# A change to a kernel

A Trainium2 kernel in raw Bass. Each change is traced through the code before it is run; then its result is given, and at the end why.

## The inputs

From the reference program:

~~~python
kernel_name = 'mk_decoder_preln_d1_seqx_r4_5ef8a4'
~~~

The reference program's inputs, by name, type and shape:

~~~text
x: float32 [16, 256, 512]
ctx_2048: float32 [16, 256, 512]
L0_attn_wq: float32 [512, 512]
L0_attn_wk: float32 [32, 512]
L0_attn_wv: float32 [32, 512]
L0_attn_wo: float32 [512, 512]
L0_attn_k_compress_w: float32 [8, 32]
L0_attn_v_compress_w: float32 [8, 32]
L0_attn_k_decompress_w: float32 [32, 8]
L0_attn_v_decompress_w: float32 [32, 8]
L0_xattn_w: float32 [512]
L0_xattn_u: float32 [512]
L0_ffn_w_gate: float32 [2048, 512]
L0_ffn_w_up: float32 [2048, 512]
L0_ffn_w_down: float32 [512, 2048]
L0_ffn_ln_weight: float32 [2048]
~~~

## The kernel

This version passes the check below. Parts that the changes do not touch are left out, as marked.

~~~python
import numpy as np
import concourse.bass as bass
from concourse import mybir
from concourse.alu_op_type import AluOpType as ALU
fp32 = mybir.dt.float32
bf16 = mybir.dt.bfloat16
ACT = mybir.ActivationFunctionType
AX = mybir.AxisListType
B, S, D = 16, 256, 512
H, HD, MLA = 16, 32, 8
I = 2048
P = 128
NT = S // P
NC = D // P
NI = I // P
BLK = 64
NW = S // BLK - 1
QUAD = P // HD
OUTS = 7 * BLK
# ... lines 20 to 24 left out
class Event:
    def __init__(self, nc, name, per=1, unit=1):
        self.sem, self.per, self.unit = nc.alloc_semaphore(name), per, unit
    def at(self, b, k=None):
        return self.unit * (self.per * b + (self.per if k is None else k + 1))
def build(nc, a, out, k_scratch, v_scratch):
    def sb(name, shape, dt=fp32):
        return nc.alloc_sbuf_tensor(name, shape, dt)
    ident = sb("ident", [P, P])
# ... lines 34 to 36 left out
    ln_eps = sb("ln_eps", [P, 2 * NT])
    rms_eps = sb("rms_eps", [P, 1])
    spare = sb("spare", [P, 1])
    warm = sb("warm", [P, 1])
    sum_eps = sb("sum_eps", [P, 1])
    wq_sb = sb("wq_sb", [P, NC, D])
    wo_sb = sb("wo_sb", [P, NC, D])
    w_up_gate = sb("w_up_gate", [P, 2, NC, I], bf16)
    w_down = sb("w_down", [P, NI, D], bf16)
# ... lines 46 to 49 left out
    grow_tab = sb("grow_tab", [P, NT, D])
# ... lines 51 to 59 left out
    wide = sb("wide", [P, 3, NC * S])
    xT, q_cos, q_sin = [wide[:, k, :].rearrange("p (c s) -> p c s", c=NC) for k in range(3)]
    heads_T = q_cos
    q_swap = xT
    ctx_T = sb("ctx_T", [P, NC, S])
    VALUES, KEYS = slice(0, NW * HD), slice(NW * HD, NW * HD + S)
    kv_b = sb("kv_b", [P, NW * HD + 3 * S])
    v_q = kv_b[:, VALUES].rearrange("p (t e) -> p t e", t=NW)
    cos_q, sin_q = [kv_b[:, NW * HD + n * S:NW * HD + (n + 1) * S] for n in (1, 2)]
    LAST = NW
    v_win = sb("v_win", [P, NW + 1, HD])
    k_win = sb("k_win", [P, S])
    ALL, HI = 0, 1
    one_win = sb("one_win", [P, 2, HD])
    arena = sb("arena", [P, NW * H * P])
    prob = arena[:, :].rearrange("p (k h q) -> p k h q", k=NW, h=H)
    tok = wide[:, 1, :].rearrange("p (t d) -> p t d", t=NT)
    tok_f = wide[:, 2, :].rearrange("p (t d) -> p t d", t=NT)
    both = (0, 1)
    rows = sb("rows", [P, 3, NT, D])
    x_rows = [rows[:, k] for k in range(3)]
    sums = sb("sums", [P, 6 * NC * S])
    GG = sums[:, 0:2 * NC * S].rearrange("p (c n s) -> p c n s", c=NC, n=2)
    state = sums[:, 2 * NC * S:2 * NC * S + 2 * NC * (S + 1)].rearrange("p (c n s) -> p c n s", c=NC, n=2)
    DEN, NUM = 0, 1
    at_soft = 2 * NC * S + 2 * NC * (S + 1)
    soft = sums[:, at_soft:at_soft + NC * OUTS].rearrange("p (c q) -> p c q", c=NC)
    amax = sb("amax", [P, 2, NT])
    q_tok = sb("q_tok", [P, NT, D], bf16)
    qT = sb("qT", [P, NC, S], bf16)
# ... lines 90 to 95 left out
    hid_w = work[:, 0:NT * I].rearrange("p (t n) -> p t n", t=NT)
    hid_q = work[:, NT * I:NT * I + NT * I // 2].bitcast(bf16).rearrange("p (t n) -> p t n", t=NT)
    hid_T = work[:, NT * I + NT * I // 2:].bitcast(bf16).rearrange("p (t c s) -> p t c s", t=NT, c=NI)
# ... lines 99 to 107 stand in the diff
        cursor[0] += n
        return arena[0:rows, at:at + n]
# ... lines 110 to 120 stand in the diff
    mats = [a["wgT"].rearrange("(c p) n -> c p n", p=P), a["wuT"].rearrange("(c p) n -> c p n", p=P),
            a["wdT"].rearrange("(k c p) n -> k p c n", p=P, c=NI // NC)]
    tern_dst = [w_up_gate[:, 0, :, :], w_up_gate[:, 1, :, :],
                w_down[:, :, :].rearrange("p (k c) n -> p k (c n)", k=NC)]
    GATE, UP, DOWN = 0, 1, 2
# ... lines 126 to 132 stand in the diff
        return bank[k][:, :].rearrange("p (c s) -> p c s", c=c)
    sc = {n: wkv_s[:, k, :] for k, n in enumerate(("grow", "decay", "u", "bonus", "shift"))}
    PAIRS = B // 2
    TOK_BANK = (1, 7)
    def event(name, per=1, unit=1):
# ... lines 138 to 145 stand in the diff
    xT_loaded, ctx_loaded = [event(n, unit=16) for n in ("xT_loaded", "ctx_loaded")]
# ... lines 147 to 155 stand in the diff
    key_kv, key_roped, grow_made, grow_kept = [event(n) for n in ("key_kv", "key_roped", "grow_made", "grow_kept")]
    key_grown, key_raw, key_ext = event("key_grown", 2), event("key_raw", 2), event("key_ext", 2)
    w_summed, w_round, w_bound, w_tern = [
# ... lines 159 to 166 left out
    q_turned = [event(f"q_turned{k}", unit=32) for k in both]
# ... lines 168 to 170 left out
        event(n, NC) for n in ("den_made", "num_made", "logged", "inverted", "weighted")]
    normed, wo_made = event("normed", 3 * NC), event("wo_made", NT)
    x1_set, x1_bn, x1_mv, x1_var, x1_rstd, x1_norm = [
        event(n, k) for n, k in (("x1_set", NT), ("x1_bn", NT), ("x1_mv", NT), ("x1_var", 1), ("x1_rstd", 1),
                                 ("x1_norm", NT))]
# ... lines 176 to 178 left out
        event(n, 2) for n in ("den_logged", "den_inverted", "refined", "y_part", "y_set")]
    y_T, x2_set, x2_bn, x2_mv, x2_var, x2_rstd = [
        event(n, k) for n, k in (("y_T", NT), ("x2_set", NT), ("x2_bn", NT), ("x2_mv", NT), ("x2_var", 1),
                                 ("x2_rstd", 1))]
    f_norm, f_peak, f_deq, f_scale, f_square, f_scaled, f_quant = [
        event(n, k) for n, k in (("f_norm", NT), ("f_peak", 3), ("f_deq", 2), ("f_scale", 1), ("f_square", 2),
                                 ("f_scaled", NT), ("f_quant", NT))]
# ... lines 186 to 190 left out
                                      ("h_scaled", 1), ("h_quant", 1))]
    down_made, out_set = event("down_made", NT), event("out_set", NT)
    hid_turned = [[event(f"hid_turned{t}{k}", unit=16) for k in both] for t in range(NT)]
# ... lines 194 to 209 stand in the diff
                sy.dma_start(k_scratch[2 * j + u, :, S:].rearrange("e (n s) -> n e s", n=2),
                             rope_rows[j % 2][0:2 * HD, u, :]).then_inc(trig_stored[j % 2].sem, 16)
        def load_weights(m, k):
            if m:
                sy.wait_ge(w_tern[m - 1].sem, w_tern[m - 1].at(0, k))
            dst = w_chunk(m, k)
            sy.dma_start(dst.rearrange("p (c n) -> p c n", n=D) if m == DOWN else dst, mats[m][k]).then_inc(
# ... lines 217 to 223 stand in the diff
            sy.dma_start(x_rows[b % 3], a["x"][b].rearrange("(t p) d -> p t d", p=P)).then_inc(res_loaded[b % 2].sem, 16)
        def load_queries(b):
            if b:
                sy.wait_ge(rotated.sem, rotated.at(b - 1))
            sy.dma_start(xT, a["xT"][b].rearrange("(c p) s -> p c s", p=P)).then_inc(xT_loaded.sem, 16)
        def load_keys(b):
            if b:
                sy.wait_ge(k_set.sem, k_set.at(b - 1))
                sy.wait_ge(v_set.sem, v_set.at(b - 1))
                sy.wait_ge(roped.sem, roped.at(b - 1))
            pair = b // 2
            sy.wait_ge(kv_stored[pair % 2].sem, kv_stored[pair % 2].at(pair // 2))
            sy.wait_ge(trig_stored[pair % 2].sem, trig_stored[pair % 2].at(pair // 2))
            sy.dma_start(kv_b[:, NW * HD:], k_scratch[b].unsqueeze(0).to_broadcast([QUAD, HD, 3 * S])).then_inc(
                kv_loaded.sem, 16)
            windows = bass.AP(v_scratch.tensor, v_scratch[b].offset, [[HD, P], [BLK * HD, NW], [1, HD]])
            sy.dma_start(v_q, windows).then_inc(kv_loaded.sem, 16)
        def load_values(b):
            if b:
                sy.wait_ge(joined.sem, joined.at(b - 1))
            sy.dma_start(ctx_T[:, :, :], a["ctxT"][b].rearrange("(c p) s -> p c s", p=P)).then_inc(ctx_loaded.sem, 16)
        def turn_queries(b, k):
            sy.wait_ge(roped.sem, roped.at(b, 2 * k + 1))
            sy.wait_ge(q_made.sem, q_made.at(b))
            to, of = [x[:, 2 * k:2 * k + 2, :] for x in (q_swap, q_sin)]
            for n in both:
                sy.dma_start(to[n:P:2], of[1 - n:P:2]).then_inc(q_turned[k].sem, 16)
        def turn_tokens(w):
            sy.wait_ge(f_quant.sem, f_quant.at(w))
            if w:
                sy.wait_ge(up_made.sem, up_made.at(w - 1))
            for t in range(NT):
                sy.dma_start(qT[:, :, t * P:(t + 1) * P], q_tok[:, t, :], transpose=True).then_inc(tok_T.sem, 16)
        def turn_hidden(f, t, k):
            sy.wait_ge(h_quant.sem, h_quant.at(f, t))
            if f:
                sy.wait_ge(down_made.sem, down_made.at(f - 1, t))
            half = slice(k * NI // 2, (k + 1) * NI // 2)
            sy.dma_start(hid_T[:, t, half, :], hid_q[:, t, k * I // 2:(k + 1) * I // 2], transpose=True).then_inc(
                hid_turned[t][k].sem, 16)
        def store(f, t):
            sy.wait_ge(out_set.sem, out_set.at(f, t))
            sy.dma_start(out[f].rearrange("(t p) d -> t p d", p=P)[t], x_rows[f % 3][:, t, :]).then_inc(out_stored[t].sem, 16)
        def next_queries(b):
            if b + 1 < B:
                load_queries(b + 1)
        def next_keys(b):
            if b + 1 < B:
                load_keys(b + 1)
        def next_residual(b):
            if b + 1 < B:
                load_residual(b + 1)
# ... lines 276 to 296 stand in the diff
            do_att, do_wkv, do_ffn = b < B, 0 <= w < B, f >= 0
            if do_att:
# ... lines 299 to 324 left out
                next_residual(b)
        for t in range(NT):
# ... lines 327 to 350 stand in the diff
            if j:
                te.wait_ge(key_raw.sem, key_raw.at(j - 1))
            te.matmul(bank[6][0:HD, :], grown_by[:, 0:HD], roped.rearrange("p u s -> p (u s)"), start=True,
                      stop=True).then_inc(key_grown.sem, 1)
            by = grown_by.rearrange("p (g e) -> p g e", g=2)
            for u in both:
                for t in range(NT):
                    n = u * NT + t
                    at = n * 2 * HD
                    last = te.matmul(bank[TOK_BANK[j % 2]][:, at:at + 2 * HD].rearrange("p (g e) -> p g e", g=2),
                                     roped[:, u, t * P:(t + 1) * P], by, start=n == 0, stop=True,
                                     skip_group_check=True)
            last.then_inc(key_grown.sem, 1)
        def column_means(dst, weights, made):
            for c in range(NC):
                last = te.matmul(dst, ones_mean, weights[:, c, :], start=c == 0, stop=c == NC - 1)
# ... lines 367 to 385 stand in the diff
            te.wait_ge(xT_loaded.sem, xT_loaded.at(b))
            if b == 0:
                te.wait_ge(wq_centred.sem, wq_centred.at(0))
                te.wait_ge(key_raw.sem, key_raw.at(PAIRS - 2))
            if b:
                te.wait_ge(x1_set.sem, x1_set.at(b - 1, k))
            for n in (2 * k, 2 * k + 1):
                for c in range(NC):
                    last = te.matmul(in_bank(k, 2)[:, n % 2, :], wq_sb[:, c, n * P:(n + 1) * P], xT[:, c, :],
                                     start=c == 0, stop=c == NC - 1)
            last.then_inc(q_made.sem, 1)
        def scores(b, c):
            if c == 0:
                if b:
                    te.wait_ge(exp_set.sem, exp_set.at(b - 1))
                else:
                    te.wait_ge(key_rows.sem, key_rows.at(PAIRS - 1))
# ... lines 403 to 407 left out
            for n in range(NW):
                window = slice(n * BLK, n * BLK + P)
                for j in range(QUAD):
                    head = slice(j * HD, (j + 1) * HD)
                    last = te.matmul(bank[j][:, n * P:(n + 1) * P], k_win[head, window], q_cos[head, c, window],
                                     start=True, stop=True, skip_group_check=True)
                    if n == NW - 1:
                        last.then_inc(scored.sem, 1)
        def four_heads(b, c, k, by):
            for n in range(NW):
                for j in range(QUAD):
                    te.matmul(bank[k][j * HD:(j + 1) * HD, n * P:(n + 1) * P], by(n), prob[:, n, QUAD * c + j, :],
                              start=n == 0, stop=True, skip_group_check=True)
            for j in range(QUAD):
                last = te.matmul(bank[k][j * HD:(j + 1) * HD, NW * P:OUTS], by(LAST), prob[:, NW - 1, QUAD * c + j, BLK:],
                                 start=False, stop=True, skip_group_check=True)
            return last
# ... lines 425 to 431 left out
        def attention_out(b, t):
# ... lines 433 to 435 left out
            for c in range(NC):
                last = te.matmul(bank[t][:, :], heads_T[:, c, t * P:(t + 1) * P], wo_sb[:, c, :],
                                 start=c == 0, stop=c == NC - 1)
            last.then_inc(wo_made.sem, 1)
        def wkv_keys(b):
            if b:
                te.wait_ge(x2_set.sem, x2_set.at(b - 1))
            for t in range(NT):
                te.wait_ge(x1_key.sem, x1_key.at(b, t))
                for c in range(NC):
                    last = te.transpose(in_bank(2 + c // 2, 2)[:, c % 2, t * P:(t + 1) * P],
                                        tok[:, t, c * P:(c + 1) * P], ident[:, :])
            last.then_inc(key_T.sem, 1)
        def wkv_back(w, t):
# ... lines 450 to 452 left out
            for c in range(NC):
                last = te.transpose(in_bank(3 - t, NC)[:, c, :], GG[:, c, NUM, t * P:(t + 1) * P], ident[:, :])
            last.then_inc(y_T.sem, 1)
        def gate_up(f, t, n):
            cols = slice(n * FN, (n + 1) * FN)
            for m, made in ((0, gate_made), (1, up_made)):
# ... lines 459 to 470 left out
                for c in range(NC):
                    last = te.matmul(bank[4 + k % 4][:, :], qT[:, c, t * P:(t + 1) * P], w_up_gate[:, m, c, cols],
                                     start=c == 0, stop=c == NC - 1)
                last.then_inc(made.sem, 1)
        def down(f, t, k):
# ... lines 476 to 479 left out
            for c in range(k * NI // 2, (k + 1) * NI // 2):
                last = te.matmul(bank[6 + t][:, :], hid_T[:, t, c, :], w_down[:, c, :],
                                 start=c == 0, stop=c == NI - 1)
            if k:
                last.then_inc(down_made.sem, 1)
        te.wait_ge(const_loads.sem, const_loads.at(0))
        te.wait_ge(win_set.sem, win_set.at(0))
        for i in range(B + 2):
# ... lines 488 to 528 left out
            if do_wkv:
                gate_up(w, 1, 0)
                gate_up(w, 1, 1)
# ... lines 532 to 538 stand in the diff
        def keep_raw(j):
            if j >= 2:
                se.wait_ge(kv_stored[j % 2].sem, kv_stored[j % 2].at(j // 2 - 1))
                se.wait_ge(key_ext.sem, key_ext.at(j - 2))
            se.wait_ge(key_grown.sem, key_grown.at(j, 0))
            se.copy(k_raw[j % 2], in_bank(6, 2)[0:HD]).then_inc(key_raw.sem, 1)
            se.wait_ge(key_raw.sem, key_raw.at(j, 0))
            se.dma_start(k_scratch[2 * j:2 * j + 2, :, 0:S].rearrange("u p n -> p u n"), k_raw[j % 2]).then_inc(
                kv_stored[j % 2].sem, 16)
            se.wait_ge(key_grown.sem, key_grown.at(j, 1))
            grown = bank[TOK_BANK[j % 2]][:, 0:4 * 2 * HD].rearrange("p (n g e) -> p g n e", n=4, g=2)
            se.copy(raw[j % 2], grown).then_inc(key_raw.sem, 1)
            se.wait_ge(key_raw.sem, key_raw.at(j))
            for u in both:
                se.dma_start(v_scratch[2 * j + u].rearrange("(t p) e -> p t e", p=P), v_raw[j % 2][:, u]).then_inc(
                    kv_stored[j % 2].sem, 16)
        def sum_weights(m, k):
            before = (m, k - 1) if k else (m - 1, NC - 1) if m else None
            if before:
                se.wait_ge(w_summed[before[0]].sem, w_summed[before[0]].at(0, before[1]))
            se.wait_ge(w_loaded[m][k].sem, w_loaded[m][k].at(0))
            se.activation(junk[:, :], w_chunk(m, k), ACT.Abs, accum_out=abs_sums[:, m, k:k + 1]).then_inc(
                w_summed[m].sem, 1)
        def wkv_tables():
# ... lines 563 to 572 stand in the diff
                se.wait_ge(grid_set.sem, grid_set.at(0))
            if b:
                se.wait_ge(num_made.sem, num_made.at(b - 1))
            se.activation(v_win[:, 0:NW, :], v_q, ACT.Identity, scale=grid[:, 0, 1:2], bias=grid[:, 2, 1:2]).then_inc(
                v_set.sem, 1)
            se.activation(v_win[BLK:P, LAST, :], v_q[BLK:P, NW - 1, :], ACT.Identity, scale=grid[BLK:P, 0, 1:2],
                          bias=grid[BLK:P, 2, 1:2]).then_inc(v_set.sem, 1)
            if b:
                se.wait_ge(scored.sem, scored.at(b - 1))
            se.activation(k_win[:, :], kv_b[:, KEYS], ACT.Identity, scale=grid[:, 0, 0:1], bias=grid[:, 2, 0:1]).then_inc(
                k_set.sem, 1)
        def probs(b, c):
            for j in range(QUAD):
                if b and c == 0 and j == 0:
                    se.wait_ge(num_made.sem, num_made.at(b - 1))
                elif c == 0 and j == 0:
                    for k in both:
                        se.wait_ge(trig_stored[k].sem, trig_stored[k].at(PAIRS // 2 - 1))
                        se.wait_ge(kv_stored[k].sem, kv_stored[k].at(PAIRS // 2 - 1))
                se.wait_ge(scored.sem, scored.at(b, QUAD * c + j))
                se.activation(prob[:, :, QUAD * c + j, :], bank[j][:, 0:NW * P].rearrange("p (k q) -> p k q", k=NW),
                              ACT.Sigmoid, scale=float(1.0 / np.sqrt(HD))).then_inc(prob_set.sem, 1)
        def logs(b, c):
# ... lines 596 to 598 left out
            se.activation(soft[:, c, :], bank[c][:, 0:OUTS], ACT.Ln, bias=sum_eps[:, :]).then_inc(
                logged.sem, 1)
        def inverses(b, c):
            se.wait_ge(logged.sem, logged.at(b, c))
            se.activation(soft[:, c, :], soft[:, c, :], ACT.Exp, scale=-1.0).then_inc(inverted.sem, 1)
        def wkv_logs(w, k):
            cs = slice(2 * k, 2 * k + 2)
            se.wait_ge(joined.sem, joined.at(w))
            se.activation(state[:, cs, DEN, 1:], GG[:, cs, DEN, :], ACT.Ln).then_inc(den_logged.sem, 1)
        def wkv_inverses(w, k):
            cs = slice(2 * k, 2 * k + 2)
            se.wait_ge(den_logged.sem, den_logged.at(w, k))
            se.activation(state[:, cs, DEN, 1:], state[:, cs, DEN, 1:], ACT.Exp, scale=-1.0).then_inc(
                den_inverted.sem, 1)
        def scale_tokens(w):
            se.wait_ge(f_norm.sem, f_norm.at(w))
            se.wait_ge(f_scale.sem, f_scale.at(w))
            for t in range(NT):
                se.activation(tok_f[:, t, :], tok_f[:, t, :], ACT.Copy, scale=amax[:, 1, t:t + 1]).then_inc(
                    f_scaled.sem, 1)
        def scale_hidden(f, t):
            se.wait_ge(z_set.sem, z_set.at(f, NF * t + NF - 1))
            se.wait_ge(h_scale.sem, h_scale.at(f, 4 * t + 3))
            se.activation(hid_w[:, t, :], hid_w[:, t, :], ACT.Copy, scale=col[t]["qscale"]).then_inc(h_scaled.sem, 1)
        def exps(b):
# ... lines 624 to 626 left out
            for c in range(NC):
                se.activation(GG[:, c, DEN, :], in_bank(2 + c // 2, 2)[:, c % 2, :], ACT.Exp,
                              bias=sc["shift"][:, c:c + 1]).then_inc(exp_set.sem, 1)
        def silu(f, t, n):
# ... lines 631 to 635 left out
            se.activation(gated[:, n % 2, :], bank[4 + 2 * (n % 2)][:, :], ACT.Silu,
                          scale=deq[:, 0, t:t + 1]).then_inc(silu_set.sem, 1)
        def squares(f, t, n):
            se.wait_ge(hid_set.sem, hid_set.at(f, NF * t + n))
            se.activation(gated[:, n % 2, :], hid[:, n % 2, :], ACT.Square,
                          accum_out=fs[:, t, n:n + 1]).then_inc(sq_set.sem, 1)
        for i in range(B + 2):
            b, w, f = i, i - 1, i - 2
# ... lines 644 to 654 stand in the diff
                probs(b, 1)
            if do_att:
# ... lines 657 to 697 left out
            if i == 0:
                sum_weights(UP, 0)
                sum_weights(UP, 1)
                sum_weights(UP, 2)
                sum_weights(UP, 3)
                sum_weights(DOWN, 0)
                sum_weights(DOWN, 1)
                sum_weights(DOWN, 2)
                sum_weights(DOWN, 3)
    def vector_program(ve):
        ve.memset(minus_half[:, :], -0.5).then_inc(eps_set.sem, 1)
        ve.memset(rms_eps[:, :], RMS_EPS).then_inc(eps_set.sem, 1)
# ... lines 710 to 733 stand in the diff
            ve.wait_ge(wq_mean.sem, wq_mean.at(0))
# ... lines 735 to 744 stand in the diff
            ve.wait_ge(key_rows.sem, key_rows.at(j))
            if j >= 2:
                ve.wait_ge(key_grown.sem, key_grown.at(j - 2))
            ve.tensor_tensor(roped_kv[j % 2], in_bank(4 + j % 2, 2)[0:3 * HD], rope_rows[j % 2], op=ALU.mult).then_inc(
                key_roped.sem, 1)
        def keys_ext(j):
            ve.wait_ge(key_raw.sem, key_raw.at(j))
            ve.tensor_reduce(ext[:, :, 0, 4 * j:4 * j + 4], raw[j % 2], AX.X, ALU.max).then_inc(key_ext.sem, 1)
            ve.tensor_reduce(ext[:, :, 1, 4 * j:4 * j + 4], raw[j % 2], AX.X, ALU.min, negate=True).then_inc(
                key_ext.sem, 1)
        def round_weights(m, k):
# ... lines 756 to 763 left out
            ve.tensor_scalar(tern_dst[m][:, k, :], w_chunk(m, k), MAGIC, None, ALU.subtract).then_inc(
                w_tern[m].sem, 1)
        def wkv_constants():
# ... lines 767 to 779 left out
            ve.memset(v_win[:, :, :], 0.0).then_inc(win_set.sem, 1)
        def window_ones():
            ve.memset(one_win[:, :, :], 0.0).then_inc(win_set.sem, 1)
            ve.wait_ge(win_set.sem, win_set.at(0, 0))
            ve.memset(one_win[:, ALL, :], 1.0).then_inc(win_set.sem, 1)
            ve.memset(one_win[BLK:P, HI, :], 1.0).then_inc(win_set.sem, 1)
        def weight_mean(m):
            ve.wait_ge(w_summed[m].sem, w_summed[m].at(0))
            ve.tensor_reduce(abs_sum[:, m:m + 1], abs_sums[:, m, :], AX.X, ALU.add).then_inc(w_col[m].sem, 1)
            ve.wait_ge(w_all[m].sem, w_all[m].at(0))
            ve.tensor_scalar(w_mean[:, m:m + 1], abs_tot[:, m:m + 1], 1.0 / (I * D), QUANT_EPS, ALU.mult,
                             ALU.max).then_inc(w_mean_set[m].sem, 1)
            ve.wait_ge(w_mean_set[m].sem, w_mean_set[m].at(0))
            ve.reciprocal(w_scale[:, m:m + 1], w_mean[:, m:m + 1]).then_inc(w_scale_set[m].sem, 1)
        def set_grid():
            both_ext = ext_all[:, :].rearrange("p (n m) -> p m n", m=2)
            ve.wait_ge(key_ext.sem, key_ext.at(PAIRS - 1))
# ... lines 797 to 802 left out
            ve.tensor_scalar(grid[:, 2, :], both_ext[:, 1, :], -1.0, None, ALU.mult).then_inc(grid_set.sem, 1)
            ve.wait_ge(grid_set.sem, grid_set.at(0, 2))
# ... lines 805 to 822 stand in the diff
            ve.wait_ge(bn.sem, bn.at(b))
            ve.memset(spare[:, :], 0.0)
            for t in range(NT):
                ve.bn_aggr(mv[:, t, :], st[:, t, :]).then_inc(mv_done.sem, 1)
        def normalise(name, src, dst, done):
            st, mv, rs = stats[name]
            for t in range(NT):
                ve.tensor_scalar(dst[:, t, :], src[:, t, :], mv[:, t, 0:1], rs[:, t:t + 1],
                                 ALU.subtract, ALU.mult).then_inc(done.sem, 1)
        def keys_grid(b):
            ve.wait_ge(kv_loaded.sem, kv_loaded.at(b))
            for n, x in ((0, kv_b[:, KEYS]), (1, kv_b[:, VALUES])):
                ve.tensor_scalar(x, x, grid[:, 2, n:n + 1], grid[:, 1, n:n + 1], ALU.subtract, ALU.mult).then_inc(
                    kv_grid.sem, 1)
            ve.wait_ge(kv_grid.sem, kv_grid.at(b, 1))
            both_kv = kv_b[:, 0:NW * HD + S]
            ve.tensor_scalar(both_kv, both_kv, MAGIC, MAGIC + 255.0, ALU.add, ALU.min).then_inc(kv_grid.sem, 1)
            ve.wait_ge(kv_grid.sem, kv_grid.at(b, 2))
            ve.tensor_scalar(both_kv, both_kv, MAGIC, 0.0, ALU.subtract, ALU.max).then_inc(kv_grid.sem, 1)
        def rope(b, k):
# ... lines 843 to 846 left out
            for dst, by in ((q_cos, cos_q), (q_sin, sin_q)):
                ve.tensor_tensor(dst[:, 2 * k:2 * k + 2, :], in_bank(k, 2), by.unsqueeze(1).to_broadcast([P, 2, S]),
                                 op=ALU.mult).then_inc(roped.sem, 1)
        def rotate(b, k):
            ve.wait_ge(q_turned[k].sem, q_turned[k].at(b))
            half = slice(2 * k, 2 * k + 2)
            ve.tensor_tensor(q_cos[:, half, :], q_cos[:, half, :], q_swap[:, half, :], op=ALU.add).then_inc(
                rotated.sem, 1)
        def blend_windows(b, c):
            num, r = bank[c], soft[:, c, :]
# ... lines 857 to 862 left out
            ve.tensor_tensor(heads_T[:, c, BLK:S].rearrange("p (n q) -> p n q", q=BLK), two[:, :, 0, :],
                             two[:, :, 1, :], op=ALU.add).then_inc(normed.sem, 1)
        def residual(b):
            ve.wait_ge(res_loaded[b % 2].sem, res_loaded[b % 2].at(b // 2))
            for t in range(NT):
                ve.wait_ge(wo_made.sem, wo_made.at(b, t))
                ve.tensor_tensor(x_rows[b % 3][:, t, :], bank[t][:, :], x_rows[b % 3][:, t, :], op=ALU.add).then_inc(x1_set.sem, 1)
                ve.wait_ge(x1_set.sem, x1_set.at(b, t))
                ve.bn_stats(stats["att"][0][:, t, :], x_rows[b % 3][:, t, :]).then_inc(x1_bn.sem, 1)
        def att_norm(b):
            row_stats("att", b, x1_bn, x1_mv)
            ve.wait_ge(x1_rstd.sem, x1_rstd.at(b))
            normalise("att", x_rows[b % 3], tok, x1_norm)
# ... lines 876 to 880 left out
        def scan(w, n):
# ... lines 882 to 885 left out
            for c in range(NC):
                ve.tensor_tensor_scan(state[:, c, n, 1:S + 1], sc["decay"][:, c:c + 1].to_broadcast([P, S]),
                                      GG[:, c, n, :], 0.0, ALU.mult, ALU.add).then_inc(state_set.sem, 1)
        def join(w):
            ve.wait_ge(first_set.sem, first_set.at(w))
            ve.wait_ge(den_first.sem, den_first.at(0))
            for c in range(NC):
                ve.wait_ge(state_set.sem, state_set.at(w, NC + c))
                ve.scalar_tensor_tensor(GG[:, c], GG[:, c], sc["bonus"][:, c:c + 1], state[:, c, :, 0:S],
                                        op0=ALU.mult, op1=ALU.add).then_inc(joined.sem, 1)
        def refine(w, k):
            cs = slice(2 * k, 2 * k + 2)
# ... lines 898 to 900 left out
        def quotient(w, k):
# ... lines 902 to 904 left out
            ve.scalar_tensor_tensor(GG[:, cs, NUM, :], GG[:, cs, DEN, :], 2.0, GG[:, cs, NUM, :],
                                    op0=ALU.subtract, op1=ALU.mult).then_inc(y_set.sem, 1)
        def wkv_residual(w, t):
            ve.wait_ge(y_T.sem, y_T.at(w, t))
            ve.wait_ge(x1_set.sem, x1_set.at(w))
            ve.tensor_tensor(x_rows[w % 3][:, t, :], x_rows[w % 3][:, t, :], bank[3 - t][:, :], op=ALU.subtract).then_inc(
                x2_set.sem, 1)
        def wkv_norm(w):
            ve.wait_ge(x2_set.sem, x2_set.at(w))
            for t in range(NT):
                ve.bn_stats(stats["wkv"][0][:, t, :], x_rows[w % 3][:, t, :]).then_inc(x2_bn.sem, 1)
            row_stats("wkv", w, x2_bn, x2_mv)
        def wkv_quantise(w):
# ... lines 918 to 921 left out
            normalise("wkv", x_rows[w % 3], tok_f, f_norm)
# ... lines 923 to 940 left out
        def wkv_round(w):
# ... lines 942 to 944 left out
            for t in range(NT):
                ve.tensor_scalar(q_tok[:, t, :], tok_f[:, t, :], MAGIC, MAGIC, ALU.add, ALU.subtract).then_inc(
                    f_quant.sem, 1)
        def hidden(f, t, n):
# ... lines 949 to 955 left out
            ve.tensor_tensor(hid[:, n % 2, :], bank[4 + k % 4][:, :], gated[:, n % 2, :], op=ALU.mult).then_inc(
# ... lines 957 to 976 left out
        def hidden_round(f, t):
            ve.wait_ge(h_scaled.sem, h_scaled.at(f, t))
            if f:
                for k in both:
                    ve.wait_ge(hid_turned[t][k].sem, hid_turned[t][k].at(f - 1))
            ve.tensor_scalar(hid_q[:, t, :], hid_w[:, t, :], MAGIC, MAGIC, ALU.add, ALU.subtract).then_inc(
                h_quant.sem, 1)
        def output(f, t):
            ve.wait_ge(down_made.sem, down_made.at(f, t))
            ve.scalar_tensor_tensor(x_rows[f % 3][:, t, :], bank[6 + t][:, :], col[t]["deq"], x_rows[f % 3][:, t, :],
# ... lines 987 to 990 left out
        for i in range(B + 2):
            b, w, f = i, i - 1, i - 2
            do_att, do_wkv, do_ffn = b < B, 0 <= w < B, f >= 0
            if do_att:
                keys_grid(b)
                rope(b, 0)
                rope(b, 1)
# ... lines 998 to 1004 stand in the diff
                round_weights(GATE, 3)
            if do_wkv:
# ... lines 1007 to 1028 left out
            if i == 0:
                weight_mean(UP)
# ... lines 1031 to 1034 left out
                weight_mean(DOWN)
# ... lines 1036 to 1058 left out
    def pool_program(ge):
        for dst, src in ((ident_bf, "ident_bf"), (blend, "blend"), (wu, "wu")):
            ge.dma_start(dst.ap(), a[src]).then_inc(const_loads.sem, 16)
        ge.dma_start(w_row, a["w_row"].to_broadcast([P, D])).then_inc(const_loads.sem, 16)
        ge.dma_start(steps_t[:, :], a["steps_t"]).then_inc(const_loads.sem, 16)
        ge.wait_ge(eps_set.sem, eps_set.at(0))
        def row_rstd(name, b, mv_done, var, rstd):
            st, mv, rs = stats[name]
            ge.wait_ge(mv_done.sem, mv_done.at(b))
            n = mv.shape[1]
            ge.tensor_tensor(rs[:, :], mv[:, :, 1], ln_eps[:, 0:n], op=ALU.add).then_inc(var.sem, 1)
            ge.wait_ge(var.sem, var.at(b))
            ge.tensor_tensor(rs[:, :], rs[:, :], minus_half[:, 0:n], op=ALU.pow).then_inc(rstd.sem, 1)
        def weight_total(m):
# ... lines 1073 to 1082 stand in the diff
        def first_state(w):
            ge.wait_ge(ctx_loaded.sem, ctx_loaded.at(w))
            if w:
# ... lines 1086 to 1090 left out
        def key_steps(b):
            for t in range(NT):
# ... lines 1093 to 1095 left out
                ge.tensor_tensor(tok[:, t, :], tok[:, t, :], grow_tab[:, t, :], op=ALU.subtract).then_inc(x1_key.sem, 1)
        def weigh_hidden(f, t, n):
            cols = slice(n * FN, (n + 1) * FN)
# ... lines 1099 to 1118 left out
        def outputs(w, k):
            cs = slice(2 * k, 2 * k + 2)
# ... lines 1121 to 1124 left out
        ge.dma_start(wo_sb[:, :, :], a["woT"].rearrange("(c p) n -> p c n", p=P)).then_inc(large_loads.sem, 16)
        ge.dma_start(lnw[:, :], a["lnw"].to_broadcast([P, I])).then_inc(large_loads.sem, 16)
        ge.wait_ge(key_kv.sem, key_kv.at(PAIRS - 1))
# ... lines 1128 to 1135 stand in the diff
                outputs(w, 1)
            if do_att:
                weigh_windows(b, 0)
# ... lines 1139 to 1141 left out
            if do_wkv:
                row_rstd("wkv", w, x2_mv, x2_var, x2_rstd)
            if do_att:
                row_rstd("att", b, x1_mv, x1_var, x1_rstd)
                key_steps(b)
            if i == 0:
                weight_total(UP)
                weight_total(DOWN)
# ... lines 1150 to 1166 left out
def tables():
    inv_freq = (1.0 / 10000.0 ** (np.arange(0, HD, 2, dtype=np.float32) / HD)).astype(np.float32)
    freqs = np.outer(np.arange(S, dtype=np.float32), inv_freq).astype(np.float32)
# ... lines 1170 to 1174 left out
    t = np.arange(S, dtype=np.float32)
    return {
        "ident": np.eye(P, dtype=np.float32),
        "ident_bf": np.eye(P).astype(mybir.dt.np(bf16)),
        "rope_kv": np.concatenate([cos.T[PAIRED], -signed.T[PAIRED], np.ones((HD, S), np.float32)]),
# ... lines 1180 to 1182 left out
def kernel(**inputs):
# ... lines 1184 to 1197 left out
    arrays = {
        **tables(),
        "x": g["x"], "xT": g["x"].transpose(0, 2, 1), "ctxT": g["ctx_2048"].transpose(0, 2, 1),
        "wqT": g["L0_attn_wq"].reshape(H, HD, D)[:, PAIRED].reshape(D, D).T, "woT": g["L0_attn_wo"].T,
        "wkvT": np.concatenate([wk[PAIRED], wk[PAIRED], g["L0_attn_wv"]]).T,
        "squeeze_T": squeeze.T, "grow_k": grow_k, "grow_v": grow_v,
        "wu": np.stack([g["L0_xattn_w"].reshape(NC, P).T, g["L0_xattn_u"].reshape(NC, P).T], 1),
        "w_row": g["L0_xattn_w"].reshape(1, D),
# ... lines 1206 to 1212 left out
    out = nc.dram_tensor("out", (B, S, D), fp32, kind="ExternalOutput").ap()
# ... lines 1214 to 1218 left out
~~~

## The check

Each version is built for the chip and then run in the instruction-level simulator with its race detector on. The run must end, and the outputs must be finite and agree with the reference within bounds. A version can fail by a data race, a semaphore race, a deadlock, NaN or inf, wrong values, a read of memory that it has not written, or a refusal by the build. The simulator fills memory that was never written with NaN and refuses most reads of bytes that still belong to an earlier tile.

## Change 1, to the kernel above

~~~diff
--- before.py
+++ after.py
@@ -99,9 +99,11 @@
     fs = sb("fs", [P, NT, NF + 8])
     col_names = ("am", "ms", "rstd", "norm", "top", "inv", "qscale", "deq")
     col = [{n: fs[:, t, NF + k:NF + k + 1] for k, n in enumerate(col_names)} for t in range(NT)]
-    x_in = [rows[:, 0:2], wide[:, 1:3, :].rearrange("p u (t d) -> p u t d", t=NT)]
-    xT_in = [sums[:, k * 2 * NC * S:(k + 1) * 2 * NC * S].rearrange("p (u c s) -> p u c s", u=2, c=NC)
-             for k in range(3)]
+    xT_in = [buf.rearrange("p (c u s) -> p c u s", c=NC, u=2) for buf in
+             [sums[:, k * 2 * NC * S:(k + 1) * 2 * NC * S] for k in range(3)] +
+             [rows[:, 0:2].rearrange("p k t d -> p (k t d)"), wide[:, 1:3, :].rearrange("p k n -> p (k n)")]]
+    IN = len(xT_in)
+    KV, MEAN = slice(0, 3 * HD), slice(3 * HD, P)
     cursor = [0]
     def small(rows, n):
         at = cursor[0]
@@ -110,11 +112,14 @@
     w_row = small(P, D)
     roped_kv = [small(3 * HD, 2 * S).rearrange("p (u s) -> p u s", u=2) for k in both]
     rope_rows = [small(3 * HD, 2 * S).rearrange("p (u s) -> p u s", u=2) for k in both]
+    at_raw = cursor[0]
     k_raw = [small(HD, 2 * S).rearrange("p (u n) -> p u n", u=2) for k in both]
+    means = [arena[MEAN, at_raw + k * 2 * S:at_raw + (k + 1) * 2 * S] for k in both]
     raw = [small(P, 2 * 2 * NT * HD).rearrange("p (g n e) -> p g n e", g=2, n=2 * NT) for k in both]
     v_raw = [raw[k][:, 1].rearrange("p (u t) e -> p u t e", u=2) for k in both]
-    wkv_sb = small(P, NC * 3 * HD).rearrange("p (c n) -> p c n", c=NC)
+    wkv_sb = small(P, NC * P).rearrange("p (c n) -> p c n", c=NC)
     ones_mean = small(P, P)
+    spread_by = arena[MEAN, cursor[0]:cursor[0] + P]
     rope_kv = small(3 * HD, S)
     grown_by = small(3 * HD, 2 * HD)
     squeeze_T, grow_k, grow_v = small(2 * MLA, 3 * HD), small(2 * MLA, HD), small(2 * MLA, HD)
@@ -126,7 +131,7 @@
     def w_chunk(m, k):
         return work[:, k * I:(k + 1) * I]
     stats = {n: (sb(f"stats_{n}", [P, k, 6]), sb(f"mv_{n}", [P, k, 2]), sb(f"rstd_{n}", [P, k]))
-             for n, k in (("x", 2 * NT), ("att", NT), ("wkv", NT))}
+             for n, k in (("att", NT), ("wkv", NT))}
     bank = [nc.alloc_psum_tensor(f"bank{k}", [P, 512], fp32) for k in range(8)]
     bank_bf = [bank[k][:, :].bitcast(bf16) for k in range(8)]
     def in_bank(k, c):
@@ -138,8 +143,7 @@
         return Event(nc, name, per, unit)
     first_loads, large_loads = event("first_loads", 6, 16), event("large_loads", 2, 16)
     const_loads = event("const_loads", 5, 16)
-    x_loaded = [[event(f"x_loaded{k}{u}", unit=16) for u in both] for k in both]
-    x_in_loaded = [event(f"x_in_loaded{k}", 2, 16) for k in range(3)]
+    x_in_loaded = [event(f"x_in_loaded{k}", 2, 16) for k in range(IN)]
     trig_stored = [event(f"trig_stored{k}", 2, 16) for k in both]
     kv_stored = [event(f"kv_stored{k}", 3, 16) for k in both]
     w_loaded = [[event(f"w_loaded{m}{k}", unit=16) for k in range(NC)] for m in range(3)]
@@ -147,9 +151,10 @@
     kv_loaded = event("kv_loaded", 2, 16)
     res_loaded = [event(f"res_loaded{k}", unit=16) for k in both]
     out_stored = [event(f"out_stored{t}", unit=16) for t in range(NT)]
-    eps_set, win_set = event("eps_set", 5), event("win_set", 4)
-    key_bn, key_mv = event("key_bn", 2 * NT), event("key_mv", 2 * NT)
-    key_var, key_rstd, key_spread, key_rows = [event(n) for n in ("key_var", "key_rstd", "key_spread", "key_rows")]
+    eps_set, win_set = event("eps_set", 7), event("win_set", 4)
+    key_mean, key_spread, key_dev, key_square, key_var, key_log, key_rstd, key_rows = [
+        event(n) for n in ("key_mean", "key_spread", "key_dev", "key_square", "key_var", "key_log", "key_rstd",
+                           "key_rows")]
     wkv_mean, wkv_centred, wq_mean, wq_centred = [
         event(n) for n in ("wkv_mean", "wkv_centred", "wq_mean", "wq_centred")]
     wq_loaded = event("wq_loaded", unit=16)
@@ -194,16 +199,12 @@
     def sq_before(t, n):
         return (0, NF * t + n - 2) if n >= 2 else (1 - t, NF * (1 - t) + n + 2)
     def sync_program(sy):
-        def load_x(j, u):
-            if j >= 2:
-                sy.wait_ge(key_bn.sem, key_bn.at(j - 2))
-            sy.dma_start(x_in[j % 2][:, u], a["x"][2 * j + u].rearrange("(t p) d -> p t d", p=P)).then_inc(
-                x_loaded[j % 2][u].sem, 16)
-        def load_columns(j, u):
-            if j >= 3:
-                sy.wait_ge(key_kv.sem, key_kv.at(j - 3))
-            sy.dma_start(xT_in[j % 3][:, u], a["xT"][2 * j + u].rearrange("(c p) s -> p c s", p=P)).then_inc(
-                x_in_loaded[j % 3].sem, 16)
+        def load_columns(j):
+            if j >= IN:
+                sy.wait_ge(key_var.sem, key_var.at(j - IN))
+            for u in both:
+                sy.dma_start(xT_in[j % IN][:, :, u, :], a["xT"][2 * j + u].rearrange("(c p) s -> p c s", p=P)).then_inc(
+                    x_in_loaded[j % IN].sem, 16)
         def store_trig(j):
             sy.wait_ge(key_rows.sem, key_rows.at(j))
             for u in both:
@@ -217,7 +218,7 @@
                 w_loaded[m][k].sem, 16)
         def load_residual(b):
             if b == 0:
-                sy.wait_ge(key_bn.sem, key_bn.at(PAIRS - 2))
+                sy.wait_ge(key_var.sem, key_var.at(3))
             if b >= 3:
                 for t in range(NT):
                     sy.wait_ge(out_stored[t].sem, out_stored[t].at(b - 3))
@@ -276,21 +277,23 @@
         def next_values(b):
             if b + 1 < B:
                 load_values(b + 1)
-        for j in range(PAIRS):
-            for u in both:
-                load_x(j, u)
-                load_columns(j, u)
-            if j >= 2:
-                store_trig(j - 2)
-            if j == 3:
-                sy.dma_start(wq_sb[:, :, :], a["wqT"].rearrange("(c p) n -> p c n", p=P)).then_inc(wq_loaded.sem, 16)
-        load_queries(0)
-        load_keys(0)
-        load_residual(0)
-        for j in (PAIRS - 2, PAIRS - 1):
-            store_trig(j)
+        for j in range(IN):
+            load_columns(j)
         for k in range(NC):
             load_weights(GATE, k)
+        load_columns(5)
+        store_trig(0)
+        sy.dma_start(wq_sb[:, :, :], a["wqT"].rearrange("(c p) n -> p c n", p=P)).then_inc(wq_loaded.sem, 16)
+        load_columns(6)
+        store_trig(1)
+        load_columns(7)
+        load_queries(0)
+        load_residual(0)
+        store_trig(2)
+        store_trig(3)
+        load_keys(0)
+        for j in range(4, PAIRS):
+            store_trig(j)
         load_values(0)
         for i in range(B + 2):
             b, w, f = i, i - 1, i - 2
@@ -327,24 +330,27 @@
             sy.wait_ge(out_stored[t].sem, out_stored[t].at(B - 1))
     def tensor_program(te):
         def keys_project(j):
-            te.wait_ge(x_in_loaded[j % 3].sem, x_in_loaded[j % 3].at(j // 3))
+            te.wait_ge(x_in_loaded[j % IN].sem, x_in_loaded[j % IN].at(j // IN))
             if j == 0:
                 te.wait_ge(wkv_centred.sem, wkv_centred.at(0))
             if j >= 2:
                 te.wait_ge(key_roped.sem, key_roped.at(j - 2))
+                te.wait_ge(key_mean.sem, key_mean.at(j - 2))
             for c in range(NC):
-                last = te.matmul(in_bank(4 + j % 2, 2)[0:3 * HD], wkv_sb[:, c, :], xT_in[j % 3][:, :, c, :],
+                last = te.matmul(in_bank(4 + j % 2, 2), wkv_sb[:, c, :], xT_in[j % IN][:, c, :, :],
                                  start=c == 0, stop=c == NC - 1)
             last.then_inc(key_kv.sem, 1)
         def keys_spread(j):
-            st, mv, rs = stats["x"]
-            te.wait_ge(key_rstd.sem, key_rstd.at(j))
+            te.wait_ge(key_mean.sem, key_mean.at(j))
             if j >= 2:
-                te.wait_ge(key_rows.sem, key_rows.at(j - 2))
-            for n in range(2 * NT):
-                last = te.transpose(bank[2 + j % 2][0:3 * HD, n * P:(n + 1) * P],
-                                    rs[:, n:n + 1].to_broadcast([P, 3 * HD]), ident[:, :])
-            last.then_inc(key_spread.sem, 1)
+                te.wait_ge(key_log.sem, key_log.at(j - 2))
+            te.matmul(bank[2 + j % 2][:, :], spread_by, means[j % 2], start=True, stop=True).then_inc(key_spread.sem, 1)
+        def keys_var(j):
+            te.wait_ge(key_square.sem, key_square.at(j))
+            for c in range(NC):
+                last = te.matmul(in_bank(2 + j % 2, 2)[KV], ones_mean[:, KV], xT_in[j % IN][:, c, :, :],
+                                 start=c == 0, stop=c == NC - 1)
+            last.then_inc(key_var.sem, 1)
         def keys_grow(j):
             roped = roped_kv[j % 2]
             te.wait_ge(key_roped.sem, key_roped.at(j))
@@ -367,19 +373,22 @@
             last.then_inc(made.sem, 1)
         te.wait_ge(eps_set.sem, eps_set.at(0))
         te.wait_ge(first_loads.sem, first_loads.at(0))
-        column_means(bank[1][:, 0:3 * HD], wkv_sb, wkv_mean)
+        column_means(bank[1][:, KV], wkv_sb[:, :, KV], wkv_mean)
         te.matmul(bank[0][0:3 * HD, 0:HD], squeeze_T, grow_k, start=True, stop=True)
         te.matmul(bank[0][0:3 * HD, HD:2 * HD], squeeze_T, grow_v, start=False, stop=True,
                   skip_group_check=True).then_inc(grow_made.sem, 1)
-        for j in range(PAIRS + 1):
+        for j in range(PAIRS + 2):
             if j < PAIRS:
                 keys_project(j)
+            if j == 2:
+                te.wait_ge(grow_kept.sem, grow_kept.at(0))
+            if j >= 2:
+                keys_grow(j - 2)
+            if j < PAIRS:
                 keys_spread(j)
-            if j == 1:
-                te.wait_ge(grow_kept.sem, grow_kept.at(0))
-            if j:
-                keys_grow(j - 1)
-            if j == PAIRS - 2:
+            if 1 <= j <= PAIRS:
+                keys_var(j - 1)
+            if j == PAIRS - 1:
                 te.wait_ge(wq_loaded.sem, wq_loaded.at(0))
                 column_means(bank[0][:, :], wq_sb, wq_mean)
         def queries(b, k):
@@ -532,7 +541,7 @@
                 gate_up(w, 1, 2)
                 gate_up(w, 1, 3)
     def scalar_program(se):
-        se.dma_start(wkv_sb, a["wkvT"].rearrange("(c p) n -> p c n", p=P)).then_inc(first_loads.sem, 16)
+        se.dma_start(wkv_sb[:, :, KV], a["wkvT"].rearrange("(c p) n -> p c n", p=P)).then_inc(first_loads.sem, 16)
         for dst, src in ((squeeze_T, "squeeze_T"), (grow_k, "grow_k"), (grow_v, "grow_v"), (ident[:, :], "ident"),
                          (rope_kv, "rope_kv")):
             se.dma_start(dst, a[src]).then_inc(first_loads.sem, 16)
@@ -563,10 +572,37 @@
             se.wait_ge(wkv_const.sem, wkv_const.at(0))
             se.activation(sc["decay"], sc["decay"], ACT.Exp).then_inc(wkv_tabs.sem, 1)
             se.activation(sc["bonus"], sc["u"], ACT.Exp).then_inc(wkv_tabs.sem, 1)
-        for j in range(PAIRS):
-            keep_raw(j)
-            if j == 1:
+        def keys_mean(j):
+            se.wait_ge(key_kv.sem, key_kv.at(j))
+            if j >= 2:
+                se.wait_ge(key_spread.sem, key_spread.at(j - 2))
+            se.copy(means[j % 2], bank[4 + j % 2][MEAN, :]).then_inc(key_mean.sem, 1)
+        def keys_square(j):
+            se.wait_ge(key_dev.sem, key_dev.at(j))
+            se.activation(xT_in[j % IN], xT_in[j % IN], ACT.Square).then_inc(key_square.sem, 1)
+        def keys_rstd(j):
+            se.wait_ge(key_var.sem, key_var.at(j))
+            if j >= 2:
+                se.wait_ge(key_roped.sem, key_roped.at(j - 2))
+                se.wait_ge(trig_stored[j % 2].sem, trig_stored[j % 2].at(j // 2 - 1))
+            rows_of = rope_rows[j % 2]
+            se.activation(rows_of, in_bank(2 + j % 2, 2)[KV], ACT.Ln, bias=ln_eps[KV, 0:1]).then_inc(key_log.sem, 1)
+            se.wait_ge(key_log.sem, key_log.at(j))
+            se.activation(rows_of, rows_of, ACT.Exp, scale=-0.5).then_inc(key_rstd.sem, 1)
+        se.wait_ge(eps_set.sem, eps_set.at(0))
+        for j in range(PAIRS + 2):
+            if j < PAIRS:
+                keys_mean(j)
+            if 1 <= j <= PAIRS:
+                keys_rstd(j - 1)
+            if j < PAIRS:
+                keys_square(j)
+            if j >= 2:
+                keep_raw(j - 2)
+            if j == 2:
                 wkv_tables()
+            if 4 <= j < 8:
+                sum_weights(GATE, j - 4)
         def set_keys(b):
             se.wait_ge(kv_grid.sem, kv_grid.at(b))
             if b == 0:
@@ -644,11 +680,6 @@
             do_att, do_wkv, do_ffn = b < B, 0 <= w < B, f >= 0
             if do_att:
                 set_keys(b)
-            if i == 0:
-                sum_weights(GATE, 0)
-                sum_weights(GATE, 1)
-                sum_weights(GATE, 2)
-                sum_weights(GATE, 3)
             if do_att:
                 probs(b, 0)
             if do_att:
@@ -710,24 +741,18 @@
         ve.memset(sum_eps[:, :], SUM_EPS).then_inc(eps_set.sem, 1)
         ve.memset(ln_eps[:, :], LN_EPS).then_inc(eps_set.sem, 1)
         ve.memset(ones_mean, 1.0 / D).then_inc(eps_set.sem, 1)
-        def keys_stats(j):
-            st, mv, rs = stats["x"]
-            if j:
-                ve.wait_ge(key_mv.sem, key_mv.at(j - 1))
-            for u in both:
-                ve.wait_ge(x_loaded[j % 2][u].sem, x_loaded[j % 2][u].at(j // 2))
-                for t in range(NT):
-                    ve.bn_stats(st[:, NT * u + t, :], x_in[j % 2][:, u, t, :]).then_inc(key_bn.sem, 1)
-            ve.wait_ge(key_bn.sem, key_bn.at(j))
-            if j:
-                ve.wait_ge(key_rstd.sem, key_rstd.at(j - 1))
-            ve.memset(spare[:, :], 0.0)
-            for n in range(2 * NT):
-                ve.bn_aggr(mv[:, n, :], st[:, n, :]).then_inc(key_mv.sem, 1)
+        ve.memset(wkv_sb[:, :, MEAN], 1.0 / D).then_inc(eps_set.sem, 1)
+        ve.memset(spread_by, 1.0 / HD).then_inc(eps_set.sem, 1)
+        def keys_dev(j):
+            ve.wait_ge(key_spread.sem, key_spread.at(j))
+            ve.tensor_tensor(xT_in[j % IN].rearrange("p c u s -> p c (u s)"),
+                             xT_in[j % IN].rearrange("p c u s -> p c (u s)"),
+                             bank[2 + j % 2][:, :].unsqueeze(1).to_broadcast([P, NC, 2 * S]),
+                             op=ALU.subtract).then_inc(key_dev.sem, 1)
         def keys_centre():
             ve.wait_ge(wkv_mean.sem, wkv_mean.at(0))
-            ve.tensor_tensor(wkv_sb, wkv_sb, bank[1][:, 0:3 * HD].unsqueeze(1).to_broadcast([P, NC, 3 * HD]),
-                             op=ALU.subtract).then_inc(wkv_centred.sem, 1)
+            ve.tensor_tensor(wkv_sb[:, :, KV], wkv_sb[:, :, KV],
+                             bank[1][:, KV].unsqueeze(1).to_broadcast([P, NC, 3 * HD]), op=ALU.subtract).then_inc(wkv_centred.sem, 1)
             ve.wait_ge(grow_made.sem, grow_made.at(0))
             ve.tensor_copy(grown_by, bank[0][0:3 * HD, 0:2 * HD]).then_inc(grow_kept.sem, 1)
         def queries_centre():
@@ -735,10 +760,8 @@
             ve.tensor_tensor(wq_sb[:, :, :], wq_sb[:, :, :], bank[0][:, :].unsqueeze(1).to_broadcast([P, NC, D]),
                              op=ALU.subtract).then_inc(wq_centred.sem, 1)
         def keys_rope(j):
-            ve.wait_ge(key_spread.sem, key_spread.at(j))
-            if j >= 2:
-                ve.wait_ge(trig_stored[j % 2].sem, trig_stored[j % 2].at(j // 2 - 1))
-            ve.tensor_tensor(rope_rows[j % 2], in_bank(2 + j % 2, 2)[0:3 * HD],
+            ve.wait_ge(key_rstd.sem, key_rstd.at(j))
+            ve.tensor_tensor(rope_rows[j % 2], rope_rows[j % 2],
                              rope_kv.unsqueeze(1).to_broadcast([3 * HD, 2, S]), op=ALU.mult).then_inc(
                 key_rows.sem, 1)
             ve.wait_ge(key_kv.sem, key_kv.at(j))
@@ -805,18 +828,19 @@
             ve.reciprocal(grid[:, 1, :], grid[:, 0, :]).then_inc(grid_set.sem, 1)
         keys_centre()
         window_ones()
-        keys_stats(0)
-        for j in range(PAIRS + 1):
-            if j + 1 < PAIRS:
-                keys_stats(j + 1)
+        for j in range(PAIRS + 2):
+            if 1 <= j <= PAIRS:
+                keys_rope(j - 1)
             if j < PAIRS:
-                keys_rope(j)
-            if j:
-                keys_ext(j - 1)
+                keys_dev(j)
+            if j >= 2:
+                keys_ext(j - 2)
             if j == 2:
                 wkv_constants()
-            if j == PAIRS - 2:
+            if j == PAIRS - 1:
                 queries_centre()
+            if j == PAIRS:
+                weight_mean(GATE)
         set_grid()
         def row_stats(name, b, bn, mv_done):
             st, mv, rs = stats[name]
@@ -998,7 +1022,6 @@
                 rotate(b, 0)
                 rotate(b, 1)
             if i == 0:
-                weight_mean(GATE)
                 round_weights(GATE, 0)
                 round_weights(GATE, 1)
                 round_weights(GATE, 2)
@@ -1073,10 +1096,7 @@
             ge.wait_ge(w_col[m].sem, w_col[m].at(0))
             ge.partition_all_reduce(abs_tot[:, m:m + 1], abs_sum[:, m:m + 1], P, bass.bass_isa.ReduceOp.add).then_inc(
                 w_all[m].sem, 1)
-        for j in range(PAIRS):
-            if j:
-                ge.wait_ge(key_spread.sem, key_spread.at(j - 1))
-            row_rstd("x", j, key_mv, key_var, key_rstd)
+        weight_total(GATE)
         ge.wait_ge(ext_col.sem, ext_col.at(0))
         ge.partition_all_reduce(ext_all[:, :], ext1[:, :], P, bass.bass_isa.ReduceOp.max).then_inc(
             ext_everywhere.sem, 1)
@@ -1128,8 +1148,6 @@
         for i in range(B + 2):
             b, w, f = i, i - 1, i - 2
             do_att, do_wkv, do_ffn = b < B, 0 <= w < B, f >= 0
-            if i == 0:
-                weight_total(GATE)
             if do_wkv:
                 first_state(w)
                 outputs(w, 0)
~~~

### Trace

1. Hunks in order.
 - `xT_in` becomes five buffers (three in `sums`, one in `rows[:,0:2]`, one in `wide[:,1:3]`), layout `p c u s`. `x_in` goes. `IN`=5, `KV`=0:96, `MEAN`=96:128.
 - Arena: `means` and `spread_by` on partitions 96-127; `wkv_sb` is 128 columns per chunk.
 - `stats["x"]` goes.
 - Semaphores: `x_loaded`, `key_bn`, `key_mv` go; `key_mean`, `key_dev`, `key_square`, `key_log` come; `eps_set` per 7.
 - Sync: `load_columns(j)`, residual wait, new prologue order.
 - PE: project with M=128, `keys_spread`, `keys_var`, loop to PAIRS+2.
 - ACT: partial `wkv_sb` load, `keys_mean`, `keys_square`, `keys_rstd`, GATE sums moved.
 - DVE: two memsets, `keys_dev`, `keys_rope` in place, `weight_mean(GATE)` moved.
 - Pool: `row_rstd("x")` loop gone, `weight_total(GATE)` moved up.

2. Sizes. Each buffer is 2·4·256=2048 floats; `sums` has 6144, `rows[:,0:2]` 2·2·512=2048, `wide[:,1:3]` 2·1024. Arena: 512+1024+1024+1024+512+512+128+256+64+96+32+32=5216, below 3·16·128=6144. `means[k]` shares columns with `k_raw[k]`, which lives on partitions 0-31. `spread_by` needs 128 columns beside `rope_kv` (256 columns, partitions 0-95). All are disjoint. Semaphore objects: 4+3+6=13 before, 5+8=13 after.

3. First writes. `eps_set`: minus_half, rms_eps, sum_eps, ln_eps, ones_mean, plus two = 7. PE waits `eps_set.at(0)` and `first_loads.at(0)` before anything; ACT waits `eps_set` before using `ln_eps`. The `wkv_sb` KV columns come from the DMA and the MEAN columns from the memset, disjoint bytes. `keys_centre` alters KV only, and `wkv_centred` gates project(0).

4. Arithmetic. Project rows 96-127 sum x·(1/512) over four chunks, the mean. Spread contracts 32 equal rows with 1/32 and gives the mean on 128 partitions. Dev subtracts, ACT squares, var multiplies by 1/512: the variance on 96 rows. Ln with bias LN_EPS, then Exp with scale -0.5, gives rstd. The multiplication by `rope_kv` then gives what the transposed rstd gave.

5. Legality. Both spread operands start at partition 96, K=32; the Trainium skill (TensorE page) lists 0/32/64/96 as row positions, and the output starts at 0. `scores` uses the same form with j=3. `keys_dev` has one PSUM and one SBUF input. Copies and memsets of 32 partitions starting at 96 stay inside a quadrant. Matmul outputs are 512 fp32, one bank.

6. Does anything overwrite `xT_in[j%5]` too early? project(j) reads it; spread(j) follows on PE, and matmuls complete in program order, so `key_spread.at(j)` covers that read before dev(j) writes. Then `key_dev` → square → `key_square` → var(j) → `key_var`. `load_columns(5)` waits `key_var.at(0)`, 6 waits at(1), 7 waits at(2). Load counts: j=7 waits 2·16·2=64 on slot 2; slot 2's first 32 completed before var(2).

7. Banks 2 and 3. spread(0) writes bank 2, dev(0) reads it, var(0) overwrites it only after `key_square(0)`, and Ln reads it after `key_var(0)`. spread(2) waits `key_log.at(0)`. Different row tiles (K=32 at 96, K=128) meet in this bank only across those waits. The next `start=True` clears the accumulation bits each time.

8. Banks 4 and 5. mean(0) reads quadrant 3, rope(0) quadrants 0-2. project(2) waits `key_roped.at(0)` and `key_mean.at(0)`. Overlap of the two readers would be in different quadrants, which do not collide. `means[0]` is rewritten by mean(2) after `key_spread.at(0)`.

9. `rope_rows`: rstd(2) on ACT waits `key_roped.at(0)` and `trig_stored[0].at(0)`=32. The DVE in-place product waits `key_rstd(2)`, so the removed trig wait is inherited. store_trig(2) follows `key_rows.at(2)`, so its increments come after the 32 was seen.

10. Deadlock, first trips. PE 0: project(0), spread(0) needing mean(0). ACT 0: mean(0), square(0) needing dev(0). DVE 0: dev(0). PE 1: project(1), spread(1), var(0). ACT 1: mean(1), rstd(0), square(1). DVE 1: rope(0), dev(1). PE 2: project(2) needs roped(0), present; grow(0) needs roped(0) and grow_kept. ACT 2: keep_raw(0) needs grown(0). DVE 2: rope(1), dev(2), ext(0), then the constants, and `wkv_tables` at ACT 2 follows.

11. Middle trip j=5. PE: project(5) needs roped(3) (DVE 4); grow(3) needs raw(2) (ACT 4); spread(5) needs mean(5) (first on ACT 5) and log(3) (ACT 4); var(4) needs square(4). ACT rstd(4) needs stored trig 2; sync issues it after `load_residual(0)`, which waits `key_var.at(3)` from PE 4. DVE rope(4) needs grown(2) from PE 4. No cycle.

12. Last trips. PE 7 does `wq_mean`; DVE 7 meets it in `queries_centre` after dev(7). GATE sums run at ACT 4-7, `weight_mean(GATE)` at DVE 8 raises `w_col`, and Pool answers with `w_all` before it waits `ext_col`, which `set_grid` produces later. grow(7), keep_raw(7) and ext(7) run at trip 9. `load_keys(0)` needs kv_stored[0] at 48 from keep_raw(0), already reached. The definition of `junk` is left out, so its address under the earlier GATE sums cannot be examined.

13. Later users of aliased memory. `load_residual(0)` writes `rows[:,0]` after `key_var.at(3)`, and slot 3 serves only j=3. `load_queries(0)` writes `wide[:,0]`, outside slot 4. `queries(0)` follows every var on PE, so `q_made` covers slot 4 before `q_cos` and `q_sin` are written.

14. Pool keeps `key_kv.at(PAIRS - 1)`, now too early: var(6) follows project(7), and `state` begins in slot 1 (j=6). Can `first_state(0)` write there during var(6)? It begins with `ctx_loaded.at(0)`. Sync issues `load_values(0)` after store_trig(7), hence after `key_rows.at(7)` ← `key_rstd(7)` ← `key_var.at(7)`. That closes it. `soft` and `GG` are reached through ACT after attention matmuls.

15. `scores(0)` on banks 0-3 waits `key_rows.at(7)`, which implies the last Ln reads of banks 2 and 3. `queries(0)` on bank 1 waits `key_raw.at(6)`, the last even use of that bank. `probs(0)` over the arena waits `scored`, past all PE reads of `means`, `spread_by` and `wkv_sb`, plus both store semaphores.

16. Nothing found breaks. The riskiest access is Pool's `first_state(0)` write into `sums`, closed by `ge.wait_ge(ctx_loaded.sem, ctx_loaded.at(w))` through store_trig(7). What remains is the unseen `junk` and small numeric shifts from Ln/Exp before the key grid rounding. The forecast is a pass.

Verdict before the run: it passes the check (chance of passing: 86 in 100).

### Result

The version passed the check.

## Why change 1 passed

A near version deadlocked:

~~~text
DeadlockException: Deadlock detected!
simulate(): machine quiescent with 12 timeline(s) still parked — deadlock:
  Core 0: DVE waits for PL, PL waits for DVE.
  Core 0: DVE is stuck at I-9248 (TensorTensor, kernel.py:822): ext_everywhere (Sem182) is 0 and must be >= 1. PL I-12726 (PartitionAllReduce, kernel.py:1100) would add 1, but comes 1 instruction after I-12724, where PL is stuck.
  Core 0: PL is stuck at I-12724 (PartitionAllReduce, kernel.py:1096): w_col0 (Sem165) is 0 and must be >= 1. DVE I-9277 (TensorReduce, kernel.py:811) would add 1, but comes 18 instructions after I-9248, where DVE is stuck.
[cut]
~~~

From that version to this one:

~~~diff
--- before.py
+++ after.py
@@ -840,4 +840,6 @@
             if j == PAIRS - 1:
                 queries_centre()
+            if j == PAIRS:
+                weight_mean(GATE)
         set_grid()
         def row_stats(name, b, bn, mv_done):
@@ -1021,5 +1023,4 @@
                 rotate(b, 1)
             if i == 0:
-                weight_mean(GATE)
                 round_weights(GATE, 0)
                 round_weights(GATE, 1)
~~~

The change moves Pool's `weight_total(GATE)` ahead of `ge.wait_ge(ext_col.sem, ext_col.at(0))`. Pool issues in program order, so it now needs `w_col[GATE]` before it can serve the grid's reduce.

DVE needs those two Pool results in one matching order. `weight_mean(GATE)` raises `w_col` and waits for `w_all`. `set_grid()` needs `ext_everywhere`. The added `if j == PAIRS: weight_mean(GATE)`, before `set_grid()`, makes both engines take the weight reduce first. Its inputs are free of the grid: `sum_weights(GATE, j - 4)` runs at ACT trips 4 to 7, on loads issued early by sync.

In the near version `weight_mean(GATE)` still stood after the grid, in the `i == 0` block. DVE stopped at I-9248 with `ext_everywhere` at 0. Pool's I-12726 would raise it, but Pool stood at I-12724 with `w_col0` at 0, and DVE's I-9277 comes 18 instructions after I-9248. That is the closed cycle, and the two differing hunks break it.

In the kernel before the change both halves came after the grid: Pool's in its own `i == 0` block, DVE's after `set_grid()`. The rule comes from the code and the message: of two in-order engines with mutual waits, neither may wait for an increment that the other issues only behind a wait which the first engine's own later instructions must meet.

On a chip. No chip run of this version is shown, and a pass in the simulator leaves that open.

The trace in hindsight. The forecast was right. Step 12 decided it: `weight_mean(GATE)` at DVE trip 8 raises `w_col`, and Pool raises `w_all` before waiting for `ext_col`, which `set_grid` feeds later. That is the ordering whose loss deadlocked the near version.

Recounted: 5216 arena floats below 6144, 13 semaphores before and after, 64 for slot 2 at j=7, 32 for `trig_stored[0].at(0)`, 48 for `kv_stored[0].at(0)`.

Step 16 ranks Pool's write into `sums` as riskiest; the run does not rank risks. Steps 12 and 16 left `junk` open, its definition being left out, and step 14 leaned on left-out lines for `soft` and `GG`. The pass settles these, and the numeric doubt of step 16, for the simulator's check only.

To carry over. When a reduce on one in-order engine is moved ahead of another, check that the engine which feeds and awaits both reaches its two halves in the same order, and that the first half's inputs do not depend on the second.
